# A change to a kernel

A Trainium2 kernel in Tile for eight cores. Each change is traced through the code before it is run; then its result is given, and at the end why.

## The inputs

From the reference program:

~~~python
kernel_name = 'mk_adj_resnorm_d4_adj_r2_e7fe7d'
~~~

The reference program's inputs, by name, type and shape, before any split over the cores:

~~~text
x: bfloat16 [2048, 256]
adj: bfloat16 [2048, 2048]
L0_gnn_W_sa: bfloat16 [256, 256]
L0_gnn_a_sa: bfloat16 [1, 512]
L0_gnn_W_gcnb: bfloat16 [256, 256]
L0_gnn_b_gcnb: bfloat16 [256]
L0_gnn_Wa: bfloat16 [1, 512]
L0_gnn_ba: bfloat16 [1]
L0_gnn_Wb: bfloat16 [1, 512]
L0_gnn_bb: bfloat16 [1]
L1_gnn_W: bfloat16 [8, 256, 32]
L1_gnn_b: bfloat16 [8, 32]
L2_gnn_W: bfloat16 [256, 256]
L2_gnn_b: bfloat16 [256]
L3_gnn_W: bfloat16 [256, 256]
L3_gnn_b: bfloat16 [256]
~~~

## The kernel

This version passes the check below.

~~~python
from concourse import bass, mybir
from concourse.masks import make_identity
BF = mybir.dt.bfloat16
F32 = mybir.dt.float32
ALU = mybir.AluOpType
ACT = mybir.ActivationFunctionType
ENG = mybir.EngineType
C8 = ("core_a", "core_b", "hbm")
EPS = 1e-5
CC = 0.01 / 0.99
def input_shard_spec():
    return {"x": (C8, None), "adj": (C8, None)}
def kernel(tc, ins, outs):
    nc = tc.nc
    ins = {k: v[:] for k, v in ins.items()}
    out = outs[0]
    groups = [list(range(8))]
    with tc.sbuf_pool(name="sb", bufs=1) as sb, tc.psum_pool(name="ps", bufs=1) as ps:
        def S(shape, dt, name, **kw):
            return sb.tile(shape, dt, name=name, **kw)
        xg0 = [S([128, 8, 256], BF, f"xg0_{t}") for t in range(2)]
        srg = S([128, 8, 4], F32, "srg")
        xg = [[S([128, 8, 256], BF, f"xg_{l}_{t}") for t in range(2)] for l in range(4)]
        sg = [[S([128, 8, 1], F32, f"sg_{l}_{t}") for t in range(2)] for l in range(3)]
        shared = [a[:] for p in sg for a in p] + [a[:] for a in xg0] + [srg[:]] + [a[:] for p in xg for a in p]
        ones = S([128, 128], BF, "ones")
        nc.vector.memset(ones[:], 1.0)
        nc.scalar.preload_act_table_set("exp_and_others")
        epst = S([128, 1], F32, "epst")
        nc.vector.memset(epst[:], EPS)
        dge = S([128, 1], F32, "dge")
        nc.vector.memset(dge[:], 1e-8)
        mhalf = S([128, 1], F32, "mhalf")
        nc.vector.memset(mhalf[:], -0.5)
        x_own = S([128, 2, 256], BF, "x_own")
        nc.sync.dma_start(out=x_own[:], in_=ins["x"].rearrange("(t p) d -> p t d", p=128))
        wsa = S([128, 2, 256], BF, "wsa")
        nc.sync.dma_start(out=wsa[:], in_=ins["L0_gnn_W_sa"].rearrange("(h p) e -> p h e", p=128))
        a_row = S([1, 512], BF, "a_row")
        nc.scalar.dma_start(out=a_row[:], in_=ins["L0_gnn_a_sa"])
        wrow = S([8, 128], BF, "wrow")
        adjn = [S([128, 2, 512], BF, f"adjn{g}") for g in range(4)]
        adj_v = ins["adj"].rearrange("(t p) m -> p t m", p=128)
        def adj_ld(eng, g):
            eng.dma_start(out=adjn[g][:], in_=adj_v[:, :, g * 512 : (g + 1) * 512])
        adj_ld(nc.sync, 0)
        adj_ld(nc.sync, 1)
        adj_ld(nc.sync, 2)
        bab = S([128, 2], BF, "bab")
        babf = S([128, 2], F32, "babf")
        wg = S([128, 2, 258], BF, "wg")
        bg = S([1, 256], BF, "bg")
        w1 = S([128, 2, 256], BF, "w1")
        w2n = S([128, 2, 256], BF, "w2n")
        w3n = S([128, 2, 256], BF, "w3n")
        b1 = S([128, 256], BF, "b1")
        b2 = S([128, 256], BF, "b2")
        b3 = S([128, 256], BF, "b3")
        ident = S([128, 128], BF, "ident")
        make_identity(nc, ident[:])
        EN = {ENG.PE, ENG.DVE, ENG.Activation, ENG.Pool, ENG.SP}
        with tc.collective(replica_groups=groups, shared_outs=shared, sems=17) as cc, tc.manual_schedule(engines=EN):
            sems = list(cc.sems)
            def bcast(i, dst, src, pat):
                inc = cc.remote_dma_broadcast_einops(dst, src, remote_sem=sems[i], repeat=pat)
                cc.wait_inc(sems[i], inc, acquire=[dst])
            dmy = ps.tile([128, 512], F32, name="dmy", tag="dmy", bufs=1)
            def warm(n):
                for _ in range(n):
                    nc.tensor.matmul(dmy[:], lhsT=ones[:, 0:128], rhs=ones[:, 0:1].to_broadcast([128, 512]), start=True, stop=True, skip_group_check=True)
            def PT(shape, dt, name, tag, bufs):
                return ps.tile(shape, dt, name=name, tag=tag, bufs=bufs)
            aT = S([128, 16, 256], BF, "aT")
            tps = []
            def adj_t(g):
                tp = PT([128, 4, 256], BF, "tp", "tp", 2)
                tps.append(tp)
                for j in range(4):
                    for t in range(2):
                        nc.tensor.transpose(tp[:, j, t * 128 : (t + 1) * 128], adjn[g][:, t, j * 128 : (j + 1) * 128], ident[:])
            def adj_c(eng, g):
                (nc.scalar.copy if eng else nc.vector.tensor_copy)(aT[:, g * 4 : g * 4 + 4, :], tps[g][:])
            warm(5)
            a_ps = PT([128, 512], F32, "a_ps", "y", 2)
            nc.tensor.matmul(a_ps[:], lhsT=ones[0:1, 0:128], rhs=a_row[:], start=True, stop=True)
            xT_ps = PT([128, 2, 256], BF, "xT_ps", "acc", 2)
            for t in range(2):
                for h in range(2):
                    nc.tensor.transpose(xT_ps[:, h, t * 128 : (t + 1) * 128], x_own[:, t, h * 128 : (h + 1) * 128], ident[:])
            xT = S([128, 2, 256], BF, "xT")
            nc.scalar.copy(xT[:], xT_ps[:])
            bcast(1, xg0[0][:], x_own[:, 0, :], "R p d -> S p R d")
            vf = S([128, 2, 2], F32, "vf")
            junk = S([128, 256], F32, "junk")
            vc = S([128, 2, 1], BF, "vc")
            vl = S([128, 2, 128], BF, "vl")
            def vec(s):
                for h in range(2):
                    nc.vector.scalar_tensor_tensor(
                        out=junk[:], in0=wsa[:, h, :], scalar=1.0, in1=a_ps[:, (1 - s) * 256 : (2 - s) * 256],
                        op0=ALU.mult, op1=ALU.mult, accum_out=vf[:, h, s : s + 1],
                    )
            vec(0)
            nc.vector.tensor_copy(vc[:], vf[:, :, 0:1])
            warm(2)
            sr_ps = PT([128, 2], F32, "sr_ps", "y", 2)
            k = 0
            for t in range(2):
                for h in range(2):
                    nc.tensor.matmul(sr_ps[:, t : t + 1], lhsT=xT[:, h, t * 128 : (t + 1) * 128], rhs=vc[:, h, :], start=(k == 0), stop=(k == 3), skip_group_check=True)
                    k += 1
            sr = S([128, 2, 2], F32, "sr")
            nc.scalar.activation(sr[:, 1, :], sr_ps[:], ACT.Exp, scale=-0.01)
            adj_ld(nc.scalar, 3)
            nc.vector.tensor_scalar(sr[:, 0, :], sr_ps[:], -1.0, None, op0=ALU.mult)
            bcast(0, srg[:], sr[:].rearrange("p a t -> p (a t)"), "R p f -> S p R f")
            bcast(2, xg0[1][:], x_own[:, 1, :], "R p d -> S p R d")
            nc.gpsimd.memset(wrow[0:1, 0:1], 0.0)
            nc.sync.dma_start(out=wrow[0:4, :], in_=ins["L0_gnn_Wa"].rearrange("o (k p) -> (o k) p", p=128))
            nc.sync.dma_start(out=wrow[4:8, :], in_=ins["L0_gnn_Wb"].rearrange("o (k p) -> (o k) p", p=128))
            nc.sync.dma_start(out=wg[:, :, 0:256], in_=ins["L0_gnn_W_gcnb"].rearrange("(h p) e -> p h e", p=128))
            nc.sync.dma_start(out=bg[:], in_=ins["L0_gnn_b_gcnb"].unsqueeze(0))
            nc.sync.dma_start(out=bab[:, 0:1], in_=ins["L0_gnn_ba"].partition_broadcast(128))
            nc.sync.dma_start(out=bab[:, 1:2], in_=ins["L0_gnn_bb"].partition_broadcast(128))
            for h in range(2):
                nc.sync.dma_start(out=w1[:, h].rearrange("p (h e) -> p h e", h=8), in_=ins["L1_gnn_W"].rearrange("h (k p) e -> k p h e", p=128)[h])
            nc.sync.dma_start(out=b1[:], in_=ins["L1_gnn_b"].rearrange("h e -> (h e)").partition_broadcast(128))
            nc.sync.dma_start(out=w2n[:], in_=ins["L2_gnn_W"].rearrange("(h p) e -> p h e", p=128))
            nc.sync.dma_start(out=w3n[:], in_=ins["L3_gnn_W"].rearrange("(h p) e -> p h e", p=128))
            nc.sync.dma_start(out=b2[:], in_=ins["L2_gnn_b"].partition_broadcast(128))
            nc.sync.dma_start(out=b3[:], in_=ins["L3_gnn_b"].partition_broadcast(128))
            vec(1)
            for h in range(2):
                nc.vector.tensor_scalar(vl[:, h, :], ones[:, 0:128], vf[:, h, 1:2], None, op0=ALU.mult)
            adj_t(0)
            adj_t(1)
            adj_c(1, 0)
            adj_c(0, 1)
            sl_ps = PT([128, 256], F32, "sl_ps", "sl", 1)
            for h in range(2):
                nc.tensor.matmul(sl_ps[:], lhsT=vl[:, h, :], rhs=xT[:, h, :], start=(h == 0), stop=(h == 1))
            accA = [PT([128, 264], F32, f"accA{t}", "acc", 2) for t in range(2)]
            lhs0 = lambda kk: xg0[kk // 8][:, kk % 8, :]
            def mm(acc, lhs, rhsT, t, ks, first, last):
                for i, (kk, c) in enumerate(ks):
                    for h in range(2):
                        nc.tensor.matmul(
                            acc[:, h * 128 : (h + 1) * 128], lhsT=lhs(kk)[:, h * 128 : (h + 1) * 128], rhs=rhsT[:, c, t * 128 : (t + 1) * 128],
                            start=(first and i == 0 and h == 0), stop=(last and i == len(ks) - 1 and h == 1), skip_group_check=True,
                        )
            KS = [[(t2 * 8 + r, r * 2 + t2) for r in range(8)] for t2 in range(2)]
            warm(1)
            adj_t(2)
            adj_c(0, 2)
            for t in range(2):
                mm(accA[t], lhs0, aT, t, KS[0][:4], True, False)
            vx = S([128, 2, 3], BF, "vx")
            tab = S([128, 2, 2], F32, "tab")
            epn = S([128, 2], F32, "epn")
            eT = S([128, 16, 256], BF, "eT")
            qm = S([128, 16, 256], BF, "qm")
            ex = S([128, 16, 256], BF, "ex")
            def e_exp(g):
                for kk in range(g * 4, g * 4 + 4):
                    nc.scalar.activation(ex[:, kk, :], sl_ps[:], ACT.Exp, scale=-0.99, bias=srg[:, kk // 2, kk % 2 : kk % 2 + 1])
            def e_qm(g):
                for kk in range(g * 4, g * 4 + 4):
                    nc.vector.tensor_scalar(qm[:, kk, :], aT[:, kk, :], 0.0, srg[:, kk // 2, 2 + kk % 2 : 3 + kk % 2], op0=ALU.not_equal, op1=ALU.mult)
            def e_min(g):
                a, b = g * 4, g * 4 + 4
                nc.vector.tensor_tensor(eT[:, a:b, :], ex[:, a:b, :], qm[:, a:b, :], op=ALU.min)
            for g in range(4):
                e_exp(g)
            e_qm(0)
            e_qm(1)
            def evac(eng, acc, name):
                s = S([128, 256], BF, name, tag="accs", bufs=4)
                if eng == 0:
                    nc.vector.tensor_copy(s[:], acc[:, 0:256])
                else:
                    nc.scalar.copy(s[:], acc[:, 0:256])
                return s
            KN = [(t2 * 8 + r, r * 2 + t2) for r in range(8) for t2 in range(2)]
            for t in range(2):
                mm(accA[t], lhs0, aT, t, KS[0][4:6], False, False)
            adj_t(3)
            adj_c(0, 3)
            e_min(0)
            wr_ps = PT([128, 8], BF, "wr_ps", "y", 2)
            nc.tensor.transpose(wr_ps[:], wrow[:], ident[0:8, 0:8])
            wrs = S([128, 8], BF, "wrs")
            nc.vector.tensor_copy(wrs[:], wr_ps[:])
            wv = wrs[:].rearrange("p (w k) -> p k w", w=2)
            for h in range(2):
                nc.gpsimd.tensor_copy(vx[:, h, 0:2], wv[:, 2 + h])
                nc.gpsimd.tensor_copy(wg[:, h, 256:258], wv[:, h])
            nc.gpsimd.tensor_copy(vx[:, :, 2:3], vf[:, :, 1:2])
            nc.gpsimd.tensor_copy(babf[:], bab[:])
            e_qm(2)
            e_min(1)
            for t in range(2):
                mm(accA[t], lhs0, aT, t, KS[1][:6], False, False)
            for t in range(2):
                mm(accA[t], lhs0, aT, t, KS[0][6:] + KS[1][6:], False, True)
            sm_ps = PT([128, 2, 3], F32, "sm_ps", "y", 2)
            k = 0
            for t in range(2):
                for h in range(2):
                    nc.tensor.matmul(sm_ps[:, t, :], lhsT=xT[:, h, t * 128 : (t + 1) * 128], rhs=vx[:, h, :], start=(k == 0), stop=(k == 3), skip_group_check=True)
                    k += 1
            sA = [evac(t, accA[t], f"sA{t}") for t in range(2)]
            e_qm(3)
            e_min(2)
            nc.vector.tensor_tensor(tab[:], sm_ps[:, :, 0:2], babf[:].unsqueeze(1).to_broadcast([128, 2, 2]), op=ALU.add)
            e_min(3)
            nc.scalar.activation(epn[:], sm_ps[:, :, 2], ACT.Exp, scale=0.01)
            nc.gpsimd.tensor_scalar(epn[:], epn[:], EPS, None, op0=ALU.mult)
            tb = S([128, 2, 256], F32, "tb")
            att = S([128, 2, 2], F32, "att")
            cst = S([128, 2, 2], F32, "cst")
            yb = [None, None]
            def post_a(t):
                yb[t] = PT([128, 258], F32, f"yb{t}", "y", 2)
                for h in range(2):
                    nc.tensor.matmul(yb[t][:], lhsT=sA[t][:, h * 128 : (h + 1) * 128], rhs=wg[:, h, :], start=(h == 0), stop=False, skip_group_check=True)
                nc.tensor.matmul(yb[t][:, 0:256], lhsT=ones[0:1, 0:128], rhs=bg[:], start=False, stop=True, skip_group_check=True)
                nc.vector.tensor_tensor(cst[:, t, :], yb[t][:, 256:258], tab[:, t, :], op=ALU.add)
                nc.scalar.activation(att[:, t, :], cst[:, t, :], ACT.Tanh, scale=0.5)
                nc.vector.tensor_scalar(cst[:, t, :], att[:, t, :], 0.5, 0.5, op0=ALU.mult, op1=ALU.add)
                nc.scalar.activation(tb[:, t, :], yb[t][:, 0:256], ACT.Copy, scale=cst[:, t, 1:2])
            accE = [PT([128, 264], F32, f"accE{t}", "acc", 2) for t in range(2)]
            mm(accE[0], lhs0, eT, 0, KN[:8], True, False)
            post_a(0)
            post_a(1)
            mm(accE[0], lhs0, eT, 0, KN[8:], False, True)
            sE = [None, None]
            sE[0] = evac(1, accE[0], "sE0")
            dn_ps = PT([128, 2], F32, "dn_ps", "tp", 2)
            ca = S([128, 2], F32, "ca")
            def den(t):
                for kk, c in KN:
                    nc.tensor.matmul(dn_ps[:, t : t + 1], lhsT=eT[:, c, t * 128 : (t + 1) * 128], rhs=ones[:, 0:1], start=(t == 0 and c == 0), stop=(t == 1 and c == 15), skip_group_check=True)
                nc.vector.tensor_tensor(ca[:, t : t + 1], dn_ps[:, t : t + 1], epn[:, t : t + 1], op=ALU.add)
                nc.vector.reciprocal(ca[:, t : t + 1], ca[:, t : t + 1])
                nc.vector.tensor_tensor(ca[:, t : t + 1], ca[:, t : t + 1], cst[:, t, 0:1], op=ALU.mult)
            den(0)
            ya = [None, None]
            z = [S([128, 256], F32, f"z{t}") for t in range(2)]
            th = [S([128, 256], F32, f"th{t}") for t in range(2)]
            u0 = [S([128, 256], BF, f"u0_{t}") for t in range(2)]
            def send(l, t, u):
                bcast(3 + 2 * l + t, xg[l][t][:], u[:], "R p d -> S p R d")
            def send_s(l, t, sc):
                bcast(11 + 2 * l + t, sg[l][t][:], sc[:], "R p f -> S p R f")
            onesd = S([128, 128], BF, "onesd")
            nc.gpsimd.memset(onesd[:], -1.0 / 256)
            w1c = S([128, 2, 256], BF, "w1c")
            wTr = S([128, 2, 2, 256], BF, "wTr")
            wT = [S([128, 2, 256], BF, f"wT{i}") for i in range(2)]
            def w_t():
                wp = PT([128, 2, 2, 256], BF, "wp", "sl", 1)
                for i, wn in enumerate((w2n, w3n)):
                    for oh in range(2):
                        for ih in range(2):
                            nc.tensor.transpose(wp[:, i, ih, oh * 128 : (oh + 1) * 128], wn[:, oh, ih * 128 : (ih + 1) * 128], ident[:])
                return wp
            dst_wc = []
            def center(src, dst, tag, bufs):
                wc = PT([128, 2, 256], F32, "wc", tag, bufs)
                dst_wc.append((dst, wc))
                for h in range(2):
                    nc.tensor.matmul(wc[:, h, :], lhsT=ident[:], rhs=src(h), start=(h == 0), stop=False, skip_group_check=True)
                    for h2 in range(2):
                        nc.tensor.matmul(wc[:, h, :], lhsT=onesd[:], rhs=src(h2), start=False, stop=(h == 1 and h2 == 1), skip_group_check=True)
            lnd = S([128, 2], F32, "lnd")
            lpd = S([128, 2], F32, "lpd")
            sqd = S([128, 2], F32, "sqd")
            epd = S([128, 2], F32, "epd")
            deg = S([128, 2], F32, "deg")
            def post_e(t):
                ya[t] = PT([128, 256], F32, f"ya{t}", "y", 2)
                for h in range(2):
                    nc.tensor.matmul(ya[t][:], lhsT=sE[t][:, h * 128 : (h + 1) * 128], rhs=wsa[:, h, :], start=(h == 0), stop=(h == 1))
                nc.vector.scalar_tensor_tensor(out=z[t][:], in0=ya[t][:], scalar=ca[:, t : t + 1], in1=tb[:, t, :], op0=ALU.mult, op1=ALU.add)
                nc.scalar.activation(th[t][:], z[t][:], ACT.Tanh, scale=0.5)
            def ln0(t):
                nc.vector.scalar_tensor_tensor(out=u0[t][:], in0=th[t][:], scalar=0.5, in1=x_own[:, t, :], op0=ALU.mult, op1=ALU.add)
                send(0, t, u0[t])
            mv = [[S([128, 2], F32, f"mv{l}_{t}") for t in range(2)] for l in range(4)]
            rs = [[S([128, 1], F32, f"rs{l}_{t}") for t in range(2)] for l in range(4)]
            def stats(l, t, src):
                st = S([128, 6], F32, f"st{l}_{t}")
                nc.vector.bn_stats(st[:], src)
                nc.vector.bn_aggr(mv[l][t][:], st[:])
            def rstd0(t):
                vv = S([128, 1], F32, f"vv{t}")
                nc.vector.tensor_scalar(vv[:], mv[0][t][:, 1:2], EPS, None, op0=ALU.add)
                nc.gpsimd.tensor_tensor(rs[0][t][:], vv[:], mhalf[:], op=ALU.pow)
                send_s(0, t, rs[0][t])
            def degrees():
                dg_ps = PT([128, 2], F32, "dg_ps", "sl", 1)
                for t in range(2):
                    for kk in range(16):
                        nc.tensor.matmul(
                            dg_ps[:, t : t + 1], lhsT=aT[:, kk, t * 128 : (t + 1) * 128], rhs=ones[:, 0:1],
                            start=(t == 0 and kk == 0), stop=(t == 1 and kk == 15), skip_group_check=True,
                        )
                nc.vector.tensor_copy(deg[:], dg_ps[:])
                nc.vector.tensor_scalar(epd[:], deg[:], 1e-8, EPS, op0=ALU.add, op1=ALU.mult)
            def deg_log():
                nc.scalar.activation(lpd[:], deg[:], ACT.Ln, bias=dge[:])
                nc.vector.tensor_scalar(lpd[:], lpd[:], 0.5, None, op0=ALU.mult)
                nc.vector.tensor_scalar(lnd[:], lpd[:], -1.0, None, op0=ALU.mult)
                nc.scalar.activation(sqd[:], lpd[:], ACT.Exp)
            wp = w_t()
            post_e(0)
            for i in range(2):
                nc.scalar.copy(wTr[:, i], wp[:, i])
            mm(accE[1], lhs0, eT, 1, KN, True, True)
            ln0(0)
            sE[1] = evac(1, accE[1], "sE1")
            stats(0, 0, u0[0][:])
            rstd0(0)
            den(1)
            post_e(1)
            ln0(1)
            nc.scalar.preload_act_table_set("natural_log_exp_and_others")
            stats(0, 1, u0[1][:])
            rstd0(1)
            center(lambda h: w1[:, h, :], w1c, "tp", 2)
            center(lambda h: wTr[:, 0, h, :], wT[0], "sl", 1)
            dg_ps = PT([128, 2], F32, "dg_ps", "tp", 2)
            for t in range(2):
                for kk in range(16):
                    nc.tensor.matmul(
                        dg_ps[:, t : t + 1], lhsT=aT[:, kk, t * 128 : (t + 1) * 128], rhs=ones[:, 0:1],
                        start=(t == 0 and kk == 0), stop=(t == 1 and kk == 15), skip_group_check=True,
                    )
            def deg_log():
                nc.vector.tensor_copy(deg[:], dg_ps[:])
                nc.vector.tensor_scalar(epd[:], deg[:], 1e-8, EPS, op0=ALU.add, op1=ALU.mult)
                nc.scalar.activation(lpd[:], deg[:], ACT.Ln, bias=dge[:])
                nc.vector.tensor_scalar(lpd[:], lpd[:], 0.5, None, op0=ALU.mult)
                nc.vector.tensor_scalar(lnd[:], lpd[:], -1.0, None, op0=ALU.mult)
                nc.scalar.activation(sqd[:], lpd[:], ACT.Exp)
            aS = [S([128, 8, 256], BF, f"aS{t}") for t in range(2)]
            bb = [[b1, b1], [S([128, 256], F32, f"bb2_{t}") for t in range(2)], [S([128, 256], F32, f"bb3_{t}") for t in range(2)]]
            def scale_a(l, t):
                for r in range(8):
                    if r % 4 == 3:
                        nc.scalar.activation(aS[t][:, r, :], aT[:, 2 * r + t, :], ACT.Copy, scale=sg[l - 1][t][:, r, :])
                    else:
                        nc.vector.tensor_scalar(aS[t][:, r, :], aT[:, 2 * r + t, :], sg[l - 1][t][:, r, :], None, op0=ALU.mult)
            def resid(l, t, u, sc):
                tmp = S([128, 256], F32, f"tmp{l}_{t}")
                rr = S([128, 256], BF, f"r{l}_{t}")
                nc.vector.tensor_scalar(tmp[:], u[:], mv[l - 1][t][:, 0:1], sc[:], op0=ALU.subtract, op1=ALU.mult)
                nc.gpsimd.tensor_tensor(rr[:], tmp[:], bb[l - 1][t][:], op=ALU.add)
                return rr
            uu, rsl = u0, rs[0]
            for l in range(1, 4):
                cur = xg[l - 1]
                y = [PT([128, 256], F32, f"yy{l}_{t}", "y", 2) for t in range(2)]
                acc = [PT([128, 264], F32, f"acc{l}_{t}", "acc", 2) for t in range(2)]
                def mml(n, t, ra, rb, first, last):
                    for r in range(ra, rb):
                        for h in range(2):
                            nc.tensor.matmul(
                                acc[n][:, h * 128 : (h + 1) * 128], lhsT=cur[t][:, r, h * 128 : (h + 1) * 128], rhs=aS[t][:, r, n * 128 : (n + 1) * 128],
                                start=(first and r == ra and h == 0), stop=(last and r == rb - 1 and h == 1), skip_group_check=True,
                            )
                rr = [None, None]
                if l > 1:
                    rr[0] = resid(l, 0, uu[0], rsl[0])
                scale_a(l, 0)
                if l == 1:
                    rr[0] = resid(l, 0, uu[0], rsl[0])
                    for dst, wc in dst_wc:
                        nc.scalar.copy(dst[:], wc[:])
                rr[1] = resid(l, 1, uu[1], rsl[1])
                scale_a(l, 1)
                if l == 1:
                    deg_log()
                    for t in range(2):
                        nc.gpsimd.tensor_scalar(bb[1][t][:], b2[:], deg[:, t : t + 1], None, op0=ALU.mult)
                        nc.gpsimd.tensor_scalar(bb[2][t][:], b3[:], sqd[:, t : t + 1], None, op0=ALU.mult)
                if l == 2:
                    nc.scalar.copy(dst_wc[2][0][:], dst_wc[2][1][:])
                mml(0, 0, 0, 8, True, False)
                mml(1, 0, 0, 4, True, False)
                mml(0, 1, 0, 8, False, True)
                s0 = evac(1, acc[0], f"s{l}_0")
                mml(1, 0, 4, 8, False, False)
                def wmm(t, s):
                    nc.tensor.matmul(y[t][:], lhsT=ident[:], rhs=rr[t][:], start=True, stop=False, skip_group_check=True)
                    for h in range(2):
                        rhs = w1c[:, h, :] if l == 1 else wT[l - 2][:, h, :]
                        nc.tensor.matmul(y[t][:], lhsT=s[:, h * 128 : (h + 1) * 128], rhs=rhs, start=False, stop=(h == 1), skip_group_check=True)
                wmm(0, s0)
                mml(1, 1, 0, 8, False, True)
                lv = [S([128, 1], F32, f"lv{l}_{t}") for t in range(2)]
                un = [S([128, 256], BF, f"u{l}_{t}") for t in range(2)]
                rq = [S([128, 1], F32, f"rq{t}") for t in range(2)] if l == 2 else rs[l]
                def ev(t):
                    nc.scalar.copy(un[t][:], y[t][:])
                    send(l, t, un[t])
                def rstd(t):
                    nc.scalar.activation(lv[t][:], mv[l][t][:, 1:2], ACT.Ln, bias=epst[:] if l < 3 else epd[:, t : t + 1])
                    nc.scalar.activation(rs[l][t][:], lv[t][:], ACT.Exp, scale=-0.5, bias=lnd[:, t : t + 1] if l == 2 else 0.0)
                    if l < 3:
                        send_s(l, t, rs[l][t])
                    if l == 2:
                        nc.scalar.activation(rq[t][:], lv[t][:], ACT.Exp, scale=-0.5, bias=lpd[:, t : t + 1])
                def fin(t):
                    nc.vector.tensor_scalar(un[t][:], y[t][:], mv[l][t][:, 0:1], rs[l][t][:], op0=ALU.subtract, op1=ALU.mult)
                    send(l, t, un[t])
                if l < 3:
                    ev(0)
                    stats(l, 0, un[0][:])
                    s1 = evac(0, acc[1], f"s{l}_1")
                    wmm(1, s1)
                    rstd(0)
                    ev(1)
                    stats(l, 1, un[1][:])
                    rstd(1)
                    if l == 1:
                        center(lambda h: wTr[:, 1, h, :], wT[1], "tp", 2)
                    warm(5 if l == 2 else 2)
                else:
                    stats(l, 0, y[0][:])
                    rstd(0)
                    s1 = evac(1, acc[1], f"s{l}_1")
                    wmm(1, s1)
                    fin(0)
                    stats(l, 1, y[1][:])
                    rstd(1)
                    fin(1)
                uu, rsl = un, rq
        ov = out.rearrange("(r t p) d -> t p r d", t=2, p=128)
        for t in range(2):
            nc.gpsimd.dma_start(out=ov[t], in_=xg[3][t][:])
~~~

## The check

Each version is built for the chip and then run in the instruction-level simulator with its race detector on. The run must end, and the outputs must be finite and agree with the reference within bounds. A version can fail by a data race, a semaphore race, a deadlock, NaN or inf, wrong values, a read of memory that it has not written, or a refusal by the build. The simulator fills memory that was never written with NaN and refuses most reads of bytes that still belong to an earlier tile. Tile gives a tile its slot at its first write; tiles of one tag take their slots in the order in which the code first writes them, while other ready work may be reordered; a deadlock over slots is found when the kernel is built.

## Change 1, to the kernel above

~~~diff
--- before.py
+++ after.py
@@ -80,7 +80,7 @@
                         nc.tensor.transpose(tp[:, j, t * 128 : (t + 1) * 128], adjn[g][:, t, j * 128 : (j + 1) * 128], ident[:])
             def adj_c(eng, g):
                 (nc.scalar.copy if eng else nc.vector.tensor_copy)(aT[:, g * 4 : g * 4 + 4, :], tps[g][:])
-            warm(5)
+            warm(4)
             a_ps = PT([128, 512], F32, "a_ps", "y", 2)
             nc.tensor.matmul(a_ps[:], lhsT=ones[0:1, 0:128], rhs=a_row[:], start=True, stop=True)
             xT_ps = PT([128, 2, 256], BF, "xT_ps", "acc", 2)
@@ -111,8 +111,8 @@
                     k += 1
             sr = S([128, 2, 2], F32, "sr")
             nc.scalar.activation(sr[:, 1, :], sr_ps[:], ACT.Exp, scale=-0.01)
+            nc.scalar.activation(sr[:, 0, :], sr_ps[:], ACT.Copy, scale=-1.0)
             adj_ld(nc.scalar, 3)
-            nc.vector.tensor_scalar(sr[:, 0, :], sr_ps[:], -1.0, None, op0=ALU.mult)
             bcast(0, srg[:], sr[:].rearrange("p a t -> p (a t)"), "R p f -> S p R f")
             bcast(2, xg0[1][:], x_own[:, 1, :], "R p d -> S p R d")
             nc.gpsimd.memset(wrow[0:1, 0:1], 0.0)
@@ -149,11 +149,14 @@
                             start=(first and i == 0 and h == 0), stop=(last and i == len(ks) - 1 and h == 1), skip_group_check=True,
                         )
             KS = [[(t2 * 8 + r, r * 2 + t2) for r in range(8)] for t2 in range(2)]
-            warm(1)
+            for t in range(2):
+                mm(accA[t], lhs0, aT, t, KS[0][:4], True, False)
             adj_t(2)
-            adj_c(0, 2)
-            for t in range(2):
-                mm(accA[t], lhs0, aT, t, KS[0][:4], True, False)
+            for t in range(2):
+                mm(accA[t], lhs0, aT, t, KS[1][:4], False, False)
+            adj_t(3)
+            wr_ps = PT([128, 8], BF, "wr_ps", "y", 2)
+            nc.tensor.transpose(wr_ps[:], wrow[:], ident[0:8, 0:8])
             vx = S([128, 2, 3], BF, "vx")
             tab = S([128, 2, 2], F32, "tab")
             epn = S([128, 2], F32, "epn")
@@ -173,6 +176,15 @@
                 e_exp(g)
             e_qm(0)
             e_qm(1)
+            adj_c(0, 2)
+            e_qm(2)
+            adj_c(0, 3)
+            e_min(1)
+            e_min(0)
+            for t in range(2):
+                mm(accA[t], lhs0, aT, t, KS[0][4:6] + KS[1][4:6], False, False)
+            for t in range(2):
+                mm(accA[t], lhs0, aT, t, KS[0][6:] + KS[1][6:], False, True)
             def evac(eng, acc, name):
                 s = S([128, 256], BF, name, tag="accs", bufs=4)
                 if eng == 0:
@@ -181,13 +193,6 @@
                     nc.scalar.copy(s[:], acc[:, 0:256])
                 return s
             KN = [(t2 * 8 + r, r * 2 + t2) for r in range(8) for t2 in range(2)]
-            for t in range(2):
-                mm(accA[t], lhs0, aT, t, KS[0][4:6], False, False)
-            adj_t(3)
-            adj_c(0, 3)
-            e_min(0)
-            wr_ps = PT([128, 8], BF, "wr_ps", "y", 2)
-            nc.tensor.transpose(wr_ps[:], wrow[:], ident[0:8, 0:8])
             wrs = S([128, 8], BF, "wrs")
             nc.vector.tensor_copy(wrs[:], wr_ps[:])
             wv = wrs[:].rearrange("p (w k) -> p k w", w=2)
@@ -196,12 +201,6 @@
                 nc.gpsimd.tensor_copy(wg[:, h, 256:258], wv[:, h])
             nc.gpsimd.tensor_copy(vx[:, :, 2:3], vf[:, :, 1:2])
             nc.gpsimd.tensor_copy(babf[:], bab[:])
-            e_qm(2)
-            e_min(1)
-            for t in range(2):
-                mm(accA[t], lhs0, aT, t, KS[1][:6], False, False)
-            for t in range(2):
-                mm(accA[t], lhs0, aT, t, KS[0][6:] + KS[1][6:], False, True)
             sm_ps = PT([128, 2, 3], F32, "sm_ps", "y", 2)
             k = 0
             for t in range(2):
@@ -288,12 +287,25 @@
                 send(0, t, u0[t])
             mv = [[S([128, 2], F32, f"mv{l}_{t}") for t in range(2)] for l in range(4)]
             rs = [[S([128, 1], F32, f"rs{l}_{t}") for t in range(2)] for l in range(4)]
+            aS = [S([128, 8, 256], BF, f"aS{t}") for t in range(2)]
+            def sc1(l, t, r):
+                if r % 4 == 3:
+                    nc.scalar.activation(aS[t][:, r, :], aT[:, 2 * r + t, :], ACT.Copy, scale=sg[l - 1][t][:, r, :])
+                else:
+                    nc.vector.tensor_scalar(aS[t][:, r, :], aT[:, 2 * r + t, :], sg[l - 1][t][:, r, :], None, op0=ALU.mult)
+            def scale_a(l, t, ra, rb):
+                for r in range(ra, rb):
+                    sc1(l, t, r)
             def stats(l, t, src):
                 st = S([128, 6], F32, f"st{l}_{t}")
                 nc.vector.bn_stats(st[:], src)
+                if l == 0 and t == 1:
+                    sc1(1, 0, 0)
                 nc.vector.bn_aggr(mv[l][t][:], st[:])
             def rstd0(t):
                 vv = S([128, 1], F32, f"vv{t}")
+                if t == 1:
+                    sc1(1, 0, 1)
                 nc.vector.tensor_scalar(vv[:], mv[0][t][:, 1:2], EPS, None, op0=ALU.add)
                 nc.gpsimd.tensor_tensor(rs[0][t][:], vv[:], mhalf[:], op=ALU.pow)
                 send_s(0, t, rs[0][t])
@@ -316,12 +328,13 @@
             post_e(0)
             for i in range(2):
                 nc.scalar.copy(wTr[:, i], wp[:, i])
-            mm(accE[1], lhs0, eT, 1, KN, True, True)
+            mm(accE[1], lhs0, eT, 1, KN[:8], True, False)
+            den(1)
+            mm(accE[1], lhs0, eT, 1, KN[8:], False, True)
             ln0(0)
             sE[1] = evac(1, accE[1], "sE1")
             stats(0, 0, u0[0][:])
             rstd0(0)
-            den(1)
             post_e(1)
             ln0(1)
             nc.scalar.preload_act_table_set("natural_log_exp_and_others")
@@ -343,14 +356,7 @@
                 nc.vector.tensor_scalar(lpd[:], lpd[:], 0.5, None, op0=ALU.mult)
                 nc.vector.tensor_scalar(lnd[:], lpd[:], -1.0, None, op0=ALU.mult)
                 nc.scalar.activation(sqd[:], lpd[:], ACT.Exp)
-            aS = [S([128, 8, 256], BF, f"aS{t}") for t in range(2)]
             bb = [[b1, b1], [S([128, 256], F32, f"bb2_{t}") for t in range(2)], [S([128, 256], F32, f"bb3_{t}") for t in range(2)]]
-            def scale_a(l, t):
-                for r in range(8):
-                    if r % 4 == 3:
-                        nc.scalar.activation(aS[t][:, r, :], aT[:, 2 * r + t, :], ACT.Copy, scale=sg[l - 1][t][:, r, :])
-                    else:
-                        nc.vector.tensor_scalar(aS[t][:, r, :], aT[:, 2 * r + t, :], sg[l - 1][t][:, r, :], None, op0=ALU.mult)
             def resid(l, t, u, sc):
                 tmp = S([128, 256], F32, f"tmp{l}_{t}")
                 rr = S([128, 256], BF, f"r{l}_{t}")
@@ -371,14 +377,15 @@
                             )
                 rr = [None, None]
                 if l > 1:
+                    scale_a(l, 0, 0, 2)
                     rr[0] = resid(l, 0, uu[0], rsl[0])
-                scale_a(l, 0)
+                scale_a(l, 0, 2, 8)
                 if l == 1:
                     rr[0] = resid(l, 0, uu[0], rsl[0])
                     for dst, wc in dst_wc:
                         nc.scalar.copy(dst[:], wc[:])
                 rr[1] = resid(l, 1, uu[1], rsl[1])
-                scale_a(l, 1)
+                scale_a(l, 1, 0, 8)
                 if l == 1:
                     deg_log()
                     for t in range(2):
~~~

### Trace

1. Hunks in order.
 - `warm(5)` becomes `warm(4)`: PE, bank of tag `dmy`.
 - `sr[:, 0, :]` moves from VectorE `tensor_scalar` to a ScalarE Copy with scale -1.0, reading `sr_ps` (tag `y`), ahead of `adj_ld(nc.scalar, 3)`.
 - `warm(1)` goes. PE order becomes accA on `KS[0][:4]`, `adj_t(2)`, accA on `KS[1][:4]`, `adj_t(3)`, then the `wr_ps` transpose (tags `acc`, `tp`, `y`).
 - VectorE gets `adj_c(0, 2)`, `e_qm(2)`, `adj_c(0, 3)`, `e_min(1)`, `e_min(0)` after `e_qm(1)`. PE gets the two remaining accA passes; the old copies go.
 - `aS`, `sc1`, `scale_a` are defined earlier; `sc1(1, 0, 0)` sits in `stats(0, 1)` and `sc1(1, 0, 1)` in `rstd0(1)`.
 - accE[1] is split at `KN[:8]` and `KN[8:]`, with `den(1)` between.
 - Layer loop: for l > 1 chunks 0 and 1 are scaled before `resid`; then `scale_a(l, 0, 2, 8)` and `scale_a(l, 1, 0, 8)`.

2. Warm-up. `dmy` has its own tag and one slot; each matmul has `start=True`, and nothing reads the bank. Four writes instead of five, and one fewer later, leave no consumer short.

3. The `sr` move. Is the ScalarE form legal? The Trainium skill's ScalarE page gives `func(scale * in + bias)`, and its PSUM page lets ScalarE read PSUM. The output is fp32 SBUF, [128, 2] from [128, 2]. Copy is in every table set, so no function is missing from the active one. Multiplying by -1.0 is exact. The layout `p (a t)` still puts -s in columns 0 and 1, as `bias=srg[:, kk // 2, kk % 2 : kk % 2 + 1]` expects. `bcast(0, srg[:], sr[:]...)` stands after both writes, so Tile's dependencies cover them. adjn[3]'s load waits behind an activation fed by the four `sr_ps` matmuls, which need only xT and vc; neither needs adjn[3].

4. accA coverage. `KS[0]` holds (r, 2r) and `KS[1]` holds (8+r, 2r+1).
 - `KS[0][:4]`: c = 0, 2, 4, 6, groups 0 and 1 of aT, with start True.
 - `KS[1][:4]`: c = 1, 3, 5, 7, same groups, kk = 8..11 from xg0[1].
 - `[4:6]` of both: c = 8, 10, 9, 11, group 2.
 - `[6:]` of both: c = 12, 14, 13, 15, group 3, with last True.
 That is 16 chunks once each, one start per bank. Are groups 2 and 3 of aT written before those reads? `adj_c(0, 2)` and `adj_c(0, 3)` precede both passes in the text, so the reads depend on those writes. accA[0] and accA[1] are separate tiles in separate banks, so neither start clears the other's bits.

5. Tag `tp`, two slots: tp0 in slot 0, tp1 in 1, tp2 in 0, tp3 in 1. tp2 needs tp0 drained by `adj_c(1, 0)` on ScalarE; tp3 needs tp1 drained by `adj_c(0, 1)` on VectorE. Both stand before the accA block and wait only on `adj_t(0)` and `adj_t(1)`. Previously `adj_c(0, 2)` came before `adj_t(3)`; does the later position lock? tp3 does not wait for tp2's copy. The slots suffice.

6. Can the in-order engines circle? PE at `KS[1][:4]` now waits earlier for xg0[1], on `sems[2]`. Its source is x_own, sent by `bcast(2, ...)`, printed before `vec(1)`. The preceding `bcast(0, ...)` needs sr, which needs PE work already passed. Every core reaches those sends without xg0[1], so a peer's send does not depend on this wait. The `wr_ps` transpose waits for wrow's two DMAs and its gpsimd memset, none fed by later PE work.
 VectorE then runs: `e_qm(0)` and `e_qm(1)` wait for srg; `adj_c(0, 2)` for `adj_t(2)`; `adj_c(0, 3)` for `adj_t(3)`; `e_min(1)` for ex, which ScalarE makes from sl_ps and srg. No PE instruction up to `adj_t(3)` or `wr_ps` needs any of those VectorE results. The edges run forward only.

7. Tag `y`: a_ps 0, sr_ps 1, wr_ps 0, sm_ps 1, yb0 0. wr_ps, written earlier, waits for a_ps's last reader, `vec(1)`, placed before `adj_t(0)`. sm_ps waits for sr_ps, whose readers are now the two ScalarE activations. yb0 waits for the `wrs` copy, which VectorE reaches after `e_min(0)`. First-write order is unchanged. sm_ps also needs vx from gpsimd, fed by `wrs`; PE's accA passes before it do not need vx.

8. e_min order. qm groups 0, 1, 2 are written before `e_min(1)` and `e_min(0)`; `e_qm(2)` reads aT group 2 after `adj_c(0, 2)`. `e_qm(3)`, `e_min(2)`, `e_min(3)` remain later, after aT group 3. All four eT groups exist before `mm(accE[0], ...)`.

9. `den(1)` inside accE[1]. dn_ps (tag `tp`, slot 0) and accE[1] (tag `acc`) are different banks, so the interleaving clears no bits. dn_ps's only start is t = 0, c = 0 in `den(0)`. The Trainium skill's PSUM page says this clears the whole bank's bits and that later unflagged writes overwrite clear columns; column 1 is therefore first overwritten, then accumulated. VectorE's `den(1)` reads epn and `cst[:, 1, 0:1]`, set by `post_a(1)`. Does VectorE stall a needed `ln0(0)`? PE needs nothing of `ln0(0)` for `den(1)`. accE's halves have start True then last True, 16 chunks. `post_e(1)` still reads `ca` after its write. dg_ps later takes dn_ps's slot, after `den(1)`'s reads.

10. `sc1(1, 0, 0)` and `sc1(1, 0, 1)`. They read sg[0][0] rows 0 and 1. Who writes sg[0][0]? `send_s(0, 0, rs[0][0])` with its `wait_inc(sems[11], ...)` runs in `rstd0(0)`, which is called before `stats(0, 1, ...)`. So the acquire precedes the read. VectorE now waits for all peers' rs[0][0] before finishing `bn_aggr` of tile 1. A peer's send of rs[0][0] needs its u0[0], stats and pow, all earlier in its own order. No peer waits for this core's tile 1 before sending tile 0, so the cross-core wait ends. `st` is an SBUF tile, so a VectorE instruction between `bn_stats` and `bn_aggr` does not disturb it.

11. Layer loop. l = 1: chunks 0 and 1 done above, 2..7 by `scale_a(l, 0, 2, 8)`; all eight precede `mml(0, 0, 0, 8, ...)`. l = 2, 3: 0..1 then 2..7, r = 3 and 7 on ScalarE. Does rewriting aS[0] rows 0 and 1 clash with the prior layer's matmuls? It is the same tile, so the write-after-read edge is tracked, and those matmuls precede `rstd`. Having VectorE wait on sg[l-1][0] before `resid` also holds nothing that `send_s(l-1, 0)` needs.

12. Weighing: no coverage gap, slot cycle or unordered pair appears. The riskiest new access is VectorE's read of sg[0][0] inside `stats(0, 1)`; `cc.wait_inc(sems[i], inc, acquire=[dst])`, reached through `rstd0(0)`, closes it. The forecast is a pass, with small residual doubt over simulator timing across cores.

Verdict before the run: it passes the check (chance of passing: 88 in 100).

### Result

The version passed the check.

## Why change 1 passed

A near version read memory that it had not written, or went out of bounds:

~~~text
concourse.bass_interp.WorkerFailure: Worker process crashed during simulation: 1 (exit code 1), 2 (exit code 1)
Worker 1 raised RuntimeError: Attempt to read data for sbuf tensor aT_161 (id: 46) accessed memory that's uninitialized
(The other workers' errors are in this exception's `raised`, and on stderr.)
~~~

From that version to this one:

~~~diff
--- before.py
+++ after.py
@@ -158,8 +158,4 @@
             wr_ps = PT([128, 8], BF, "wr_ps", "y", 2)
             nc.tensor.transpose(wr_ps[:], wrow[:], ident[0:8, 0:8])
-            for t in range(2):
-                mm(accA[t], lhs0, aT, t, KS[0][4:6] + KS[1][4:6], False, False)
-            for t in range(2):
-                mm(accA[t], lhs0, aT, t, KS[0][6:] + KS[1][6:], False, True)
             vx = S([128, 2, 3], BF, "vx")
             tab = S([128, 2, 2], F32, "tab")
@@ -186,4 +182,8 @@
             e_min(1)
             e_min(0)
+            for t in range(2):
+                mm(accA[t], lhs0, aT, t, KS[0][4:6] + KS[1][4:6], False, False)
+            for t in range(2):
+                mm(accA[t], lhs0, aT, t, KS[0][6:] + KS[1][6:], False, True)
             def evac(eng, acc, name):
                 s = S([128, 256], BF, name, tag="accs", bufs=4)
~~~

The risk is the order of `aT` writes and reads. Chunks 8 to 15 of `aT` (groups 2 and 3) are filled only by `adj_c(0, 2)` and `adj_c(0, 3)`, and both now stand behind `e_qm(1)`: this change moves the first there from above the accA passes, and the second, which was already behind it, now also follows `e_qm(2)`. The matmuls over `KS[0][4:6] + KS[1][4:6]` read chunks 8, 10, 9, 11, and those over `KS[0][6:] + KS[1][6:]` read 12, 14, 13, 15. Tile derives waits from accesses in the order the code is written, so a read written before its producer gets no wait on it.

The near version put both accA passes straight after the `wr_ps` transpose, before either copy. Its message says that data of `aT_161` was read while uninitialized. The message names neither the instruction nor the chunk; likely it was a TensorE matmul of the first of these passes, on group 2. The hunks shown only move those two loops.

In this version they stand after `e_min(0)`, hence after `adj_c(0, 2)` and `adj_c(0, 3)`, and the writes gate the reads. The earlier passes use `KS[0][:4]` and `KS[1][:4]`, chunks 0 to 7, which `adj_c(1, 0)` and `adj_c(0, 1)` fill above them.

The rule comes from the Tile dependency tracking and the code; the message confirms it. No run on a chip is shown.

The trace in hindsight. Step 4 decided it: it listed chunks 8 to 15 and observed that both copies precede both passes in the text. The step counts hold on recount: 16 chunks once each, two `tp` slots, `y` slots 0, 1, 0, 1, 0, and `sems[11]` for `sg[0][0]`. Step 12 named the VectorE read of `sg[0][0]` as the riskiest new access, while the near version broke at `aT`; that read is closed by the acquire on `sems[11]`, as step 10 says. The pass settles, for the simulator, the cross-core doubt of step 12. No step rested on left-out lines.

To carry over. When a change regroups matmuls and moves the copies that fill their operand, list the chunk indices each pass reads and check that the copy filling each one is written earlier in the code, since Tile gives a read no wait on a later write.
